# A change to a kernel

A Trainium2 kernel in raw Bass. Each change is traced through the code before it is run; then its result is given, and at the end why.

## The inputs

From the reference program:

~~~python
kernel_name = 'mk_conv_attn_hybrid_d4_conv_nchw128_r4_3234c6'
~~~

The reference program's inputs, by name, type and shape:

~~~text
x: float32 [8, 32, 16, 16]
L0_conv_w_off: float32 [18, 32, 3, 3]
L0_conv_b_off: float32 [18]
L0_conv_w_dcn: float32 [32, 32, 3, 3]
L1_conv_conv_w: float32 [16, 32, 3, 3]
L1_conv_bn1_g: float32 [16]
L1_conv_bn1_b: float32 [16]
L1_conv_bn1_m: float32 [16]
L1_conv_bn1_v: float32 [16]
L1_conv_cg1_w: float32 [1, 16, 1, 1]
L1_conv_cg1_b: float32 [1]
L1_conv_cgbn_g: float32 [1]
L1_conv_cgbn_b: float32 [1]
L1_conv_cgbn_m: float32 [1]
L1_conv_cgbn_v: float32 [1]
L1_conv_cg2_w: float32 [16, 1, 1, 1]
L1_conv_cg2_b: float32 [16]
L1_conv_tau: float32 [8, 1, 1]
L2_attn_ln_w: float32 [32]
L2_attn_ln_b: float32 [32]
L2_attn_w_qkv: float32 [32, 384]
L2_attn_w_out: float32 [128, 32]
L2_attn_b_out: float32 [32]
L2_attn_res_w: float32 [8, 1, 33, 1]
L2_ffn_gate_w: float32 [16, 32]
L2_ffn_gate_b: float32 [16]
L2_ffn_weight1: float32 [16, 33, 128]
L2_ffn_weight2: float32 [16, 129, 32]
L3_attn_v_matrix: float32 [4, 8, 1, 32, 32]
L3_attn_q_matrix: float32 [4, 8, 1, 32, 32]
L3_ffn_ffn_w1: float32 [33, 19, 32, 128]
L3_ffn_ffn_b1: float32 [33, 19, 128]
L3_ffn_ffn_w2: float32 [33, 19, 128, 32]
L3_ffn_ffn_b2: float32 [33, 19, 32]
L3_ffn_wq: float32 [33, 19, 32, 32]
L3_ffn_wk: float32 [33, 19, 32, 32]
L3_ffn_wv: float32 [33, 19, 32, 32]
L3_ffn_wo: float32 [33, 19, 32, 32]
L3_ffn_attn_mask: bool [33, 19]
L3_ffn_ffn_mask: bool [33, 19]
~~~

## The kernel

This version passes the check below. Parts that the changes do not touch are left out, as marked.

~~~python
from contextlib import ExitStack
import numpy as np
import concourse.bass as bass
from concourse import mybir
from concourse.alu_op_type import AluOpType as ALU
F32 = mybir.dt.float32
I32 = mybir.dt.int32
U32 = mybir.dt.uint32
ACT = mybir.ActivationFunctionType
AX = mybir.AxisListType
B, C, HH, WW = 8, 32, 16, 16
N = HH * WW
P = 128
BI, BG, PT = 4, 2, 2
KK = 9
NOFF = 2 * KK
CH = 16
HEADS, DH, LM = 8, 16, 16
PINV = 6
KRES = 33
EXP, HID = 16, 128
LAYERS, LHEADS = 4, 8
LAG = 4
NB, NOPS = 33, 19
PLACES = (3, 3, 4)
NONE = 4096
SMALL = 16 * 2
LATE = 16 * 10
# ... lines 29 to 36 left out
CST = {}
_at = 0
for _n, _k in (("ident", P), ("flip", P), ("mask4", BI), ("mask8", HEADS), ("base", PT * NOFF),
               ("eye32", C), ("iota", 16), ("rep16", P), ("mask16", P), ("swap", P), ("dft", 2 * 3 * N), ("eye16", 16)):
    CST[_n] = (_at, _at + _k)
    _at += _k
CST_COLS = _at
CST_EARLY = CST["dft"][0]
PAR = ("bn_g", "bn_b", "bn_m", "bn_v", "cg2_w", "cg2_b", "cg1_w", "cg1_b", "cgbn_g", "cgbn_b", "cgbn_m",
       "cgbn_v", "tau", "gate_b")
ROWS = {"b_off": (0, NOFF), "b_out": (NOFF, NOFF + C)}
ROW_COLS = NOFF + C
TOEP_PAD = 512
REC_A = HID + 4 * C + 1
REC_B = C + 1
SEMS = (
# ... lines 53 to 58 left out
    "qk_mm", "q_ev", "k_ev", "pool_in", "lk_mm", "lk_ev", "ql_bd", "kl_bd", "v_mm", "v_ev", "sim2_mm",
    "sim3_mm", "a3_max", "a3_exp", "a3T_mm", "a3T_ev", "w3_mm", "w3_ev", "sim1_mm", "a1_sub", "a1_exp",
    "a1_norm", "a1_sum", "a1T_mm", "a1T_ev", "res_mm", "res_ev", "a2_sub", "a2_exp", "x_bd", "xT_mm", "xT_ev",
    "xc_mm", "xc_ev", "y0_mm", "w0_set", "v_new", "vq", "y_bd", "t_sum",
    "cr_in", "cr_max", "pi_mm", "t_ready", "w2_mm", "w2_ev", "w2_evD",
    "oT_mm", "oT_ev", "ao_mm", "ao_ev",
    "lg_mm", "lg_max", "lg_exp", "topk", "mT_mm", "mT_ev", "pl_mm", "pl_ev", "hid_mm", "hid_ev", "hidT_ev", "eo_mm",
    "eo_ev", "eoT_mm", "eo_bd", "moe_mm",
# ... lines 67 to 74 left out
FFT_MM = {"featT": 1, "f2": 2, "cg": 3, "gT": 4, "inv": 5}
FFT_EV = {"featT": 1, "f2": 2, "gT": 3}
class Own:
    def __init__(self, eng, sem):
        self.eng, self.sem, self.n = eng, sem, 0
    def link(self, ins):
        self.n += 1
        ins.then_inc(self.sem, 1)
        self.eng.wait_ge(self.sem, self.n)
    def restart(self):
        self.eng.sem_clear(self.sem)
        self.n = 0
def build(nc, x, cst, w32, par, rows, toep, w_out, moe_w1, moe_w2, moe_b2, am, fm, keys, rec_a, rec_b, out):
    ctx = ExitStack()
    with ctx:
        def sb(name, cols, dt=F32, parts=P):
            return ctx.enter_context(nc.sbuf_tensor(name, [parts, cols], dt))[:, :]
        S = {n: ctx.enter_context(nc.semaphore(n)) for n in SEMS}
        ps = [ctx.enter_context(nc.psum_tensor(f"ps{i}", [P, 512], F32))[:, :] for i in range(8)]
        xC = sb("xC", 512)
        cstb = sb("cstb", CST_COLS)
# ... lines 96 to 104 left out
        def cst_(n):
            return cstb[:, CST[n][0]:CST[n][1]]
        def w32_(n):
            return w32b[:, W32[n][0]:W32[n][1]]
        def par_(n):
            return parb[:, PAR.index(n):PAR.index(n) + 1]
        def row_(n):
            return rowb[:, ROWS[n][0]:ROWS[n][1]]
        ident, mask4, mask8, iota = cst_("ident"), cst_("mask4"), cst_("mask8"), cst_("iota")
        dft = cst_("dft").rearrange("p (t n) -> p t n", t=PT)
        arena = sb("arena", 20480)
        def ar(at, cols):
            return arena[:, at:at + cols]
# ... lines 118 to 129 left out
        small = sb("small", 512)
        T = sb("T", 512)
# ... lines 132 to 137 left out
        GS = ar(0, 4608).rearrange("p (g t b k o) -> p g t b k o", g=BG, t=PT, b=BI, k=KK)
        hat = ar(4608, 4608).rearrange("p (t b k a q) -> p t b k a q", t=PT, b=B, k=KK, a=2)
        ST = ar(9216, 4096).rearrange("p (c t y x) -> p c t y x", c=B, t=PT, y=HH)
        SQ = ar(13312, 4096).rearrange("p (c q n) -> p c q n", c=B, q=PT)
# ... lines 142 to 152 left out
        cg = sb("cg", N)
        qT, kT, V, a1, a1T, a3, a3T, res, oT = (ar(2048 * i, 2048) for i in range(9))
        toepb = sb("toepb", HEADS * 384).rearrange("p (h n) -> p h n", h=HEADS)
        ql_bd, kl_bd, bdXT, bdX, bdY, w3_bd = (
            sb(n, 1024).rearrange("p (b h m) -> p b h m", b=B, h=HEADS)
            for n in ("ql_bd", "kl_bd", "bdXT", "bdX", "bdY", "w3_bd"))
        bdZ = bdX
        res_st = scr.rearrange("p (j n) -> p j n", j=BG * PT)
        w2_bd = kT[:, 0:1024].rearrange("p (b h m) -> p b h m", b=B, h=HEADS)
        ql, kl, XM = (sb(n, P).rearrange("p (b m) -> p b m", b=B) for n in ("ql", "kl", "XM"))
        pU1, pU2, pV, pVq = (a3[:, 256 * i:256 * i + 256].rearrange("p (b m) -> p b m", b=B) for i in range(4))
        XTc = a3[:, 1024:1024 + P].rearrange("p (b m) -> p b m", b=B)
        xpool = sb("xpool", BG * LM)
        xpool_bd = sb("xpool_bd", P)
        qkv_bd = ar(16384, 3 * BI * P).rearrange("p (w b n) -> p w b n", w=3, b=BI)
# ... lines 168 to 175 left out
        ZT_, ZC = sb("ZT_", 512), sb("ZC", 512)
# ... lines 177 to 200 left out
        def expand16(compact):
            return compact.unsqueeze(2).to_broadcast([P, compact.shape[1], HEADS, 16])
        def mask8_for(nb):
            return mask8.unsqueeze(1).unsqueeze(3).to_broadcast([P, nb, HEADS, 16])
        def window(buf, g, y0, x0, rows):
            return buf[:, g, y0:y0 + rows, x0:x0 + WW]
        def arr3(a, k):
            return a.rearrange("p (j k) -> p j k", k=k)
        def norm_std(n):
            return small[:, 208:224] if n == 2 else small[:, 64:80]
        def settled(eng):
            eng.sem_inc(S["passed"], 1)
# ... lines 213 to 229 left out
        def _(sp):
            sp.dma_start(xC.rearrange("p (g n) -> p g n", g=BG),
                         x.rearrange("(g b) c n -> (b c) g n", g=BG)).then_inc(S["x_in"], 16)
            sp.dma_start(cstb[:, 0:CST_EARLY], cst[:, 0:CST_EARLY]).then_inc(S["cst_in"], 16)
            sp.dma_start(rowb, rows.partition_broadcast(P)).then_inc(S["par_in"], 16)
            sp.dma_start(parb, par.unsqueeze(0).to_broadcast([B, CH, len(PAR)])).then_inc(S["par_in"], 16)
            sp.dma_start(cstb[:, CST_EARLY:CST_COLS], cst[:, CST_EARLY:CST_COLS]).then_inc(S["late_in"], 16)
            sp.dma_start(w32b[:, W32_EARLY:W32_COLS], w32[:, W32_EARLY:W32_COLS].unsqueeze(0)
                         .to_broadcast([BI, C, W32_COLS - W32_EARLY])).then_inc(S["late_in"], 16)
            sp.dma_start(toepb, bass.AP(tensor=toep.tensor, offset=0, ap=[[1, P], [TOEP_PAD, HEADS], [1, 384]])
                         ).then_inc(S["late_in"], 16)
            sp.dma_start(woutb, w_out).then_inc(S["late_in"], 16)
            sp.dma_start(w1b.rearrange("d (e h) -> d e h", e=EXP), moe_w1).then_inc(S["late_in"], 16)
            sp.dma_start(w2b.rearrange("h (e o) -> h e o", e=EXP), moe_w2).then_inc(S["late_in"], 16)
            sp.dma_start(b2b, moe_b2).then_inc(S["late_in"], 16)
            sp.dma_start(maskb, am).then_inc(S["late_in"], 16)
            sp.dma_start(flagb, fm).then_inc(S["late_in"], 16)
            sp.wait_ge(S["off_mm"], BG)
            sp.dma_start(keyb, keys).then_inc(S["late_in"], 16)
            def fetch(last_used):
                k = sp.value_load(keyi[0:1, 0:1], min_val=0, max_val=2 * NONE)
                with sp.If(k < NONE):
                    rec = nc.s_assert_within(sp.snap(k // 4), 0, NB * NOPS - 1, skip_runtime_bounds_check_because=
                                             "a key below NONE is an active step's, so its record exists")
                    if last_used is not None:
                        sp.wait_ge(S["w_used"], last_used)
                        settled(sp)
                    sp.dma_start(recA, rec_a[bass.ds(rec, 1), :, :].to_broadcast([BI, C, REC_A])
                                 ).then_inc(S["w_in"], 16)
                    sp.dma_start(recB, rec_b[bass.ds(rec, 1), :, :].rearrange("a c n -> (a c) n")
                                 ).then_inc(S["w_in"], 16)
                with sp.Else():
                    sp.wait_ge(S["out_ready"], 1)
                    sp.dma_start(out.rearrange("(g b) c n -> (b c) g n", g=BG),
                                 outC.rearrange("p (g n) -> p g n", g=BG)).then_inc(S["out_st"], 16)
            def step(n, k):
                sp.sem_inc(S["op_read"], 1)
                sp.wait_ge(S["op_ev"], n + 2)
                settled(sp)
                fetch(n + 1)
            sp.wait_ge(S["op_ev"], 1)
            fetch(None)
            routed(sp, step)
            sp.wait_ge(S["out_st"], 16)
# ... lines 274 to 296 left out
            nc.gpsimd.tensor_scalar(cgw, cst_("mask16"), par_("cg1_w"), None, ALU.mult).then_inc(S["pool_bd"], 1)
# ... lines 298 to 317 left out
            nc.gpsimd.tensor_tensor(ql_bd, expand16(ql), mask8_for(B), ALU.mult).then_inc(S["ql_bd"], 1)
            pool.wait_ge(S["ct_in"], 1)
            nc.gpsimd.tensor_tensor(T, T, t0, ALU.add).then_inc(S["t_sum"], 1)
# ... lines 321 to 355 left out
            def step(n, k):
                pool.sem_inc(S["op_read"], 1)
                pool.wait_ge(S["op_ev"], n + 2)
                settled(pool)
                add_if_last(n + 2)
# ... lines 361 to 365 left out
        def _(pe):
            mm = nc.tensor.matmul
            tr = nc.tensor.transpose
            def to_C(src, bank, n):
                for g in range(BG):
                    for t in range(PT):
                        c0 = (t * B + g * BI) * C
                        last = tr(ps[bank][:, (g * PT + t) * P:(g * PT + t + 1) * P], src[:, c0:c0 + P], ident)
                last.then_inc(n, 1)
            pe.wait_ge(S["xn"], 2 * BG)
            pe.wait_ge(S["pool_bd"], 1)
            for g in range(BG):
                for k in range(KK):
                    last = mm(ps[g][0:BI * NOFF, 0:N], off_bd[:, k, :, :], window(xnp, g, k // 3, k % 3, 16),
                              start=(k == 0), stop=(k == KK - 1))
# ... lines 381 to 399 left out
            pe.wait_ge(S["pool_zero"], 2)
            for g in range(BG):
                mm(ps[4 + g][:, 0:N], zeros, xn[:, 0:N], start=True, stop=False)
            pe.sem_inc(S["dcn_mm"], BG)
            pe.sem_inc(S["tr"], B)
            def transposes(k, g):
                for c in range(g * BI, g * BI + BI):
                    pe.wait_ge(S["prod"], k * B + c + 1)
                    pe.wait_ge(S["s_ev"], k * B + c + 1)
                    for q in range(PT):
                        for t in range(PT):
                            last = tr(ps[c % BI][:, (q * PT + t) * P:(q * PT + t + 1) * P],
                                      ST[:, c, t, q * 8:q * 8 + 8, :], ident)
                    last.then_inc(S["tr"], 1)
            def products(k, g):
                pe.wait_ge(S["gst"], k * BG + g + 1)
                pe.wait_ge(S["s_ev"], k * B + (g + 2) * BI)
                for q in range(PT):
                    for bi in range(BI):
                        last = mm(ps[4 + g][32 * bi:32 * bi + 32, 0:N], Gst[:, g, q, bi, :],
                                  SQ[:, g * BI + bi, q, :], start=False, stop=False, skip_group_check=True)
                last.then_inc(S["dcn_mm"], 1)
# ... lines 422 to 431 left out
            products(KK - 1, 1)
            for g in range(BG):
                mm(ps[4 + g][:, 0:N], zeros, xn[:, 0:N], start=False, stop=True).then_inc(S["dcn_mm"], 1)
            pe.wait_ge(S["x1_ready"], BG)
            pe.wait_ge(S["pool_bd"], 4)
            for g in range(BG):
                for k in range(KK):
# ... lines 439 to 457 left out
                    last = tr(ps[0][:, (t * BG + g) * P:(t * BG + g + 1) * P],
                              x1C[:, g * N + t * P:g * N + t * P + P], ident)
            last.then_inc(S["toT_mm"], 1)
            pe.wait_ge(S["gated"], 2)
            for a in range(2):
                for t in range(PT):
                    last = tr(ps[7][:, (a * PT + t) * P:(a * PT + t + 1) * P],
# ... lines 465 to 472 left out
                for t in range(PT):
                    last = tr(ps[1][:, (n * PT + t) * P:(n * PT + t + 1) * P], src[:, t * P:t * P + P], ident)
            last.then_inc(S["toT_mm"], 1)
            pe.wait_ge(S["ct_in"], 1)
            to_C(ln_b, 0, S["ct_mm"])
            pe.wait_ge(S["ct_ev"], 1)
            pe.wait_ge(S["late_in"], LATE)
# ... lines 480 to 518 left out
            for b in range(B):
                last = tr(ps[b // 4][:, (b % 4) * P:(b % 4) * P + P], bdX[:, b, :, :], ident)
            last.then_inc(S["xT_mm"], 1)
            mm(ps[4][:, P:2 * P], cst_("mask16"), XM.rearrange("p b m -> p (b m)"), start=True, stop=True)
            for b in range(B):
                last = mm(ps[4][:, 16 * b:16 * b + 16], bdX[:, b, :, :], cst_("eye16"), start=True, stop=True)
            last.then_inc(S["xc_mm"], 1)
            pe.wait_ge(S["late_in"], LATE)
            Vb = V.rearrange("p (b t n) -> p b t n", b=B, t=PT)
            def residual(t):
                for h in range(HEADS):
                    for s in range(PT):
                        col = (1 - t + s) * P
                        last = mm(ps[2 * t + h // 4][:, (h % 4) * P:(h % 4) * P + P], toepb[:, h, col:col + P],
                                  Vb[:, :, s, h * DH:h * DH + DH], start=(s == 0), stop=(s == PT - 1))
                    if h % 4 == 3:
                        last.then_inc(S["res_mm"], 1)
            pe.wait_ge(S["xT_ev"], 2)
            residual(0)
            pe.wait_ge(S["xc_ev"], 1)
            for b in range(B):
                last = mm(ps[7][:, 16 * b:16 * b + 16], bdXT[:, b, :, :], XTc[:, b, :], start=True, stop=True)
            last.then_inc(S["y0_mm"], 1)
            for bi in range(BI):
                if bi == BI - 1:
                    pe.wait_ge(S["v_new"], 1)
                for g in range(BG):
                    for t in range(PT):
                        c0 = 512 * bi + g * N + t * P
                        last = mm(ps[4 + bi][:, (g * PT + t) * P:(g * PT + t + 1) * P], qT[:, c0:c0 + P],
                                  kl_bd[:, 2 * bi + g, :, :], start=True, stop=True)
                last.then_inc(S["sim1_mm"], 1)
            pe.wait_ge(S["w3_ev"], 1)
            residual(1)
            pe.wait_ge(S["res_ev"], 2)
            def product(bank, half, rhs, lo):
                for j in range(4):
                    b = half * 4 + j
                    last = mm(ps[bank + half][:, 32 * j + lo:32 * j + 32], bdY[:, b, :, :], rhs[:, b, lo:32],
                              start=True, stop=True)
                last.then_inc(S["pi_mm"], 1)
            def pinv_step(it, before_first, before_second, lo):
                before_first(it)
                for half in range(2):
                    pe.wait_ge(S["y_bd"], it * 2 + 1 + half)
                    pe.wait_ge(S["vq"], it * 2 + 1 + half)
                    product(0, half, pVq, lo)
                before_second(it)
                for half in range(2):
                    pe.wait_ge(S["t_ready"], it * 4 + 1 + half)
                    product(2, half, pU1, lo)
                for half in range(2):
                    pe.wait_ge(S["t_ready"], it * 4 + 3 + half)
                    product(0, half, pU2, lo)
            def nothing(it):
                pass
            def turn_residual(it):
                pe.wait_ge(S["gst"], it + KK * BG)
                pe.wait_ge(S["res_ev"], it + 3)
                for j in range(BG * PT):
                    last = mm(ps[4][:, j * P:j * P + P], res_st[:, j, :], cst_("flip"), start=True, stop=True)
                last.then_inc(S["res_mm"], 1)
# ... lines 581 to 585 left out
                        last = tr(ps[4 + bi][:, j * P:j * P + P], a1[:, 512 * bi + j * P:512 * bi + j * P + P],
                                  ident)
                    last.then_inc(S["a1T_mm"], 1)
            pinv_step(0, nothing, lambda it: pe.wait_ge(S["res_ev"], 4), 0)
            pe.wait_ge(S["a1_sub"], BI)
            with pe.Fori(1, PINV - 1) as it:
                pinv_step(it, turn_residual, nothing, 0)
            pinv_step(PINV - 1, transpose_a1, nothing, 16)
            for b in range(B):
                pe.wait_ge(S["y_bd"], 2 * PINV + 1 + b // 4)
                last = mm(ps[b // 4][:, (b % 4) * P:(b % 4) * P + P], bdZ[:, b, :, :], w3_bd[:, b, :, :],
                          start=True, stop=True)
            last.then_inc(S["w2_mm"], 1)
# ... lines 599 to 615 left out
                    last = tr(ps[1][:, (t * BG + g) * P:(t * BG + g + 1) * P],
                              lnC[:, g * N + t * P:g * N + t * P + P], ident)
            last.then_inc(S["ao_mm"], 1)
            pe.wait_ge(S["ct_in"], 2)
            to_C(t0, 3, S["ct_mm"])
            pe.wait_ge(S["ct_ev"], 2)
            pe.wait_ge(S["pool_bd"], 6)
            for g in range(BG):
                last = mm(ps[2][64 * g:64 * g + 64, 0:N], gate_bd, lnC[:, g * N:g * N + N], start=True, stop=True)
            last.then_inc(S["lg_mm"], 1)
            pe.wait_ge(S["topk"], 1)
            for t in range(PT):
                last = tr(ps[3][:, t * P:t * P + P], probs[:, t * P:t * P + P], ident)
            last.then_inc(S["mT_mm"], 1)
# ... lines 630 to 657 left out
            for t in range(PT):
                last = mm(ps[0][:, t * N:t * N + N], probs[:, t * P:t * P + P], eo_bd, start=True, stop=True)
            last.then_inc(S["moe_mm"], 1)
            pe.wait_ge(S["ct_in"], 3)
            for g in range(BG):
                for t in range(PT):
                    c0 = (t * B + g * BI) * C
# ... lines 665 to 668 left out
            VT = w32_("v").rearrange("p (l n) -> p l n", l=LAYERS)
# ... lines 670 to 715 left out
                    last = mm(ps[0][:, c0:c0 + P], ZC[:, g * N + t * P:g * N + t * P + P],
                              m_la[:, g * P:g * P + P], start=True, stop=True)
            last.then_inc(S["la_zm"], 1)
            pe.wait_ge(S["ct_in"], 4)
            to_C(ln_b, 1, S["ct_mm"])
            to_C(T, 0, S["ct_mm"])
            pe.wait_ge(S["ct_ev"], 4)
            pe.wait_ge(S["op_ev"], 1)
            def step(n, k):
                pe.sem_inc(S["op_read"], 1)
# ... lines 726 to 791 left out
                        last = mm(ps[1][32 * bi:32 * bi + 32, :], w2c[:, 0:C], f1[:, 512 * bi:512 * bi + 512],
                                  start=True, stop=True)
                    last.then_inc(S["f2mm"], 1)
                with pe.Else():
                    pe.sem_inc(S["f1_mm"], BI)
                    pe.sem_inc(S["f2mm"], 1)
                    pe.sem_inc(S["tok_mm"], 1)
# ... lines 799 to 805 left out
        def _(act):
            own = Own(act, S["act_own"])
            af = nc.scalar.activation
            def half_of(a, half):
                return a[:, 4 * half:4 * half + 4].rearrange("p b h m -> p (b h m)")
            def ln_std(n):
                act.wait_ge(S["var"], n + 2)
                af(norm_std(n), small[:, 48:64], ACT.Sqrt).then_inc(S["std"], 1)
            def evac_C(bank, dst, n):
                act.wait_ge(S["ct_mm"], n)
                af(dst, ps[bank], ACT.Copy).then_inc(S["ct_ev"], 1)
# ... lines 817 to 888 left out
            for half in range(2):
                af(half_of(bdXT, half), ps[half], ACT.Copy).then_inc(S["xT_ev"], 1)
            act.wait_ge(S["cr_in"], 2)
            af(pV[:, :, 16:32], XM, ACT.Copy, scale=small[:, 34:35]).then_inc(S["w0_set"], 1)
            rr4 = res.rearrange("p (t b h e) -> p t h b e", t=PT, b=B, h=HEADS)
            def residual(n):
                act.wait_ge(S["res_mm"], n + 1)
                af(rr4[:, n // 2, 4 * (n % 2):4 * (n % 2) + 4],
                   ps[n].rearrange("p (h b e) -> p h b e", h=4, b=B), ACT.Copy).then_inc(S["res_ev"], 1)
            def scale_state(half):
                h = slice(4 * half, 4 * half + 4)
                af(pVq[:, h, :], pV[:, h, :], ACT.Copy, scale=0.25).then_inc(S["vq"], 1)
            residual(0)
            residual(1)
            act.wait_ge(S["w0_set"], 1)
            act.wait_ge(S["v_new"], 1)
            for half in range(2):
                scale_state(half)
            for bi in range(BI):
                act.wait_ge(S["a1_sub"], bi + 1)
                v = a1[:, 512 * bi:512 * bi + 512]
                af(v, v, ACT.Exp).then_inc(S["a1_exp"], 1)
            residual(2)
            residual(3)
            def pinv_step(it, before_scaling):
                before_scaling(it)
                for half in range(2):
                    act.wait_ge(S["v_new"], it * 2 + 2 + half)
                    scale_state(half)
            def residual_turned(it):
                act.wait_ge(S["res_mm"], it + 4)
                af(oT.rearrange("p (b n) -> p b n", b=BI)[:, bass.ds(it - 1, 1), :], ps[4].unsqueeze(1),
                   ACT.Copy).then_inc(S["res_ev"], 1)
            pinv_step(0, lambda it: None)
            with act.Fori(1, PINV - 1) as it:
                pinv_step(it, residual_turned)
            for bi in range(BI):
                act.wait_ge(S["a1T_mm"], bi + 1)
                af(a1T[:, 512 * bi:512 * bi + 512], ps[4 + bi], ACT.Copy).then_inc(S["a1T_ev"], 1)
            act.wait_ge(S["w2_mm"], 1)
            af(half_of(w2_bd, 0), ps[0], ACT.Copy).then_inc(S["w2_ev"], 1)
            act.wait_ge(S["ao_mm"], 1)
# ... lines 931 to 956 left out
            def step(n, k):
                act.sem_inc(S["op_read"], 1)
                fl = act.snap(k % 4)
                ffn = act.snap(k % 2)
                with act.If(fl >= 2):
                    act.wait_ge(S["rq_mm"], n * 2 + 2)
                    af(rk, ps[6], ACT.Copy).then_inc(S["rk_ev"], 1)
                    act.wait_ge(S["rv_mm"], n + 1)
                    af(rv, ps[5], ACT.Copy).then_inc(S["rv_ev"], 1)
                    for b in range(B + LAG):
                        if b < B:
                            act.wait_ge(S["sc_max"], n * B + b + 1)
                            for t in range(PT):
                                last = af(pr[:, b * 512 + t * N:b * 512 + t * N + N], ps[b][:, t * N:t * N + N],
                                          ACT.Exp, bias=rmax[:, 2 * b + t:2 * b + t + 1],
                                          accum_out=rsum[:, 2 * b + t:2 * b + t + 1])
                            last.then_inc(S["sc_exp"], 1)
                        if b >= LAG:
                            a = b - LAG
                            act.wait_ge(S["pT_mm"], n * B + a + 1)
                            af(prT[:, a * 512:a * 512 + 512], ps[a], ACT.Copy).then_inc(S["pT_ev"], 1)
                with act.Else():
                    act.sem_inc(S["rk_ev"], 1)
                    act.sem_inc(S["rv_ev"], 1)
                    act.sem_inc(S["sc_exp"], B)
                    act.sem_inc(S["pT_ev"], B)
                with act.If(ffn != 0):
                    act.wait_ge(S["w1_bd"], n + 1)
                    for bi in range(BI):
                        act.wait_ge(S["f1_mm"], n * BI + bi + 1)
                        af(f1[:, 512 * bi:512 * bi + 512], ps[4 + bi], ACT.Relu, bias=w2c[:, C:C + 1]
                           ).then_inc(S["f1_ev"], 1)
                with act.Else():
                    act.sem_inc(S["f1_ev"], BI)
                act.wait_ge(S["op_ev"], n + 2)
                settled(act)
            routed(act, step)
        @block.vector
        def _(dve):
# ... lines 996 to 1013 left out
            def layernorm(src, dst, eps, n):
                centre(src, dst, eps)
                return tt_(arr3(dst, C), arr3(ln_a, C), bc16(scale_of(n)), ALU.mult)
# ... lines 1017 to 1169 left out
                    link(ins)
            link(v_.tensor_reduce(mx, XM, AX.X, ALU.add, apply_absolute_value=True))
            link(v_.tensor_reduce(small[:, 16:17], mx, AX.X, ALU.max))
            dve.wait_ge(S["xc_mm"], 1)
            v_.tensor_reduce(small[:, 17:18], ps[4][:, P:2 * P], AX.X, ALU.max).then_inc(S["cr_in"], 1)
            v_.tensor_copy(flat(XTc), ps[4][:, 0:P]).then_inc(S["xc_ev"], 1)
            dve.wait_ge(S["cr_max"], 1)
            link(tt_(small[:, 34:35], small[:, 32:33], small[:, 33:34], ALU.mult))
            v_.reciprocal(small[:, 34:35], small[:, 34:35]).then_inc(S["cr_in"], 1)
            dve.wait_ge(S["cr_in"], 2)
            def spread(dst, cols, half):
                h = slice(4 * half, 4 * half + 4)
                tt_(dst[:, h], pV[:, h, cols].unsqueeze(2).to_broadcast([P, 4, HEADS, 16]), mask8_for(4), ALU.mult
                    ).then_inc(S["y_bd"], 1)
            dve.wait_ge(S["y0_mm"], 1)
            ts_(pV[:, :, 0:16], ps[7][:, 0:P].rearrange("p (b m) -> p b m", b=B), small[:, 34:35], None, ALU.mult
                ).then_inc(S["v_new"], 1)
            dve.wait_ge(S["v_new"], 1)
            for half in range(2):
                spread(bdY, slice(0, 16), half)
            mx1 = small[:, 384:512]
            def a1_sums(bi):
                dve.wait_ge(S["a1_exp"], bi + 1)
                r = small[:, 256 + 32 * bi:288 + 32 * bi]
                link(v_.tensor_reduce(r, arr3(a1[:, 512 * bi:512 * bi + 512], 16), AX.X, ALU.add))
                v_.reciprocal(r, r).then_inc(S["a1_sum"], 1)
# ... lines 1196 to 1200 left out
                    m.unsqueeze(2).to_broadcast([P, 32, 16]), ALU.subtract).then_inc(S["a1_sub"], 1)
                if bi:
                    a1_sums(bi - 1)
            def pinv_step(it, dst, lo):
                for n, (k, u) in enumerate(((7.0, pU1), (15.0, pU2), (13.0, pV))):
                    for half in range(2):
                        h = slice(4 * half, 4 * half + 4)
                        dve.wait_ge(S["pi_mm"], it * 6 + 1 + 2 * n + half)
                        stt(u[:, h, lo:32], pVq[:, h, lo:32], k,
                            ps[2 * (n % 2) + half][:, 0:P].rearrange("p (b m) -> p b m", b=4)[:, :, lo:32],
                            ALU.mult, ALU.subtract).then_inc(S["t_ready" if n < 2 else "v_new"], 1)
                        if n == 2:
                            dve.wait_ge(S["v_new"], it * 2 + 2 + half)
                            spread(dst, slice(lo, lo + 16), half)
            pinv_step(0, bdY, 0)
            a1_sums(BI - 1)
            own.restart()
            with dve.Fori(1, PINV - 1) as it:
                pinv_step(it, bdY, 0)
            pinv_step(PINV - 1, bdZ, 16)
            dve.wait_ge(S["w2_mm"], 1)
            v_.tensor_copy(w2_bd[:, 4:8], ps[1].rearrange("p (b h e) -> p b h e", b=4, h=HEADS)
                           ).then_inc(S["w2_evD"], 1)
# ... lines 1224 to 1373 left out
def constants():
    c = np.zeros((P, CST_COLS), np.float32)
    p = np.arange(P)
    def put(n, a):
        c[:, CST[n][0]:CST[n][1]] = a.reshape(P, -1)
# ... lines 1379 to 1394 left out
    co, si = np.cos(ang), np.sin(ang)
    d = np.concatenate([co, -si, -co], 1).reshape(PT, P, 3 * N).transpose(1, 0, 2)
    put("dft", d)
    put("eye16", p[:, None] % 16 == np.arange(16))
    return c
def kernel(x, **w):
    from concourse import bacc
    from concourse.bass_utils import run_bass_kernel_spmd
    w = {k: np.asarray(v) for k, v in w.items()}
    def taps(a):
        return a.transpose(1, 2, 3, 0).reshape(C, -1)
    def words(mask):
        return np.pad(mask.view(np.uint8).reshape(1, -1, 1), ((0, 0), (0, 0), (0, 3))).view(np.int32)[:, :, 0]
    arrays = {
        "x": np.ascontiguousarray(np.asarray(x).reshape(B, C, N)),
        "cst": constants(),
        "w32": np.concatenate([
            taps(w["L0_conv_w_off"]), taps(w["L0_conv_w_dcn"]), taps(w["L1_conv_conv_w"]), w["L2_attn_w_qkv"],
            w["L2_ffn_gate_w"].T, np.stack([w["L2_attn_ln_w"], w["L2_attn_ln_b"]], 1),
            w["L3_attn_v_matrix"][:, :, 0].transpose(3, 0, 1, 2).reshape(C, -1),
            w["L3_attn_q_matrix"][:, :, 0].transpose(3, 0, 1, 2).reshape(C, -1)], 1),
        "par": np.stack([
            w["L1_conv_bn1_g"], w["L1_conv_bn1_b"], w["L1_conv_bn1_m"], w["L1_conv_bn1_v"],
            w["L1_conv_cg2_w"].reshape(CH), w["L1_conv_cg2_b"], w["L1_conv_cg1_w"].reshape(CH)]
            + [np.broadcast_to(w["L1_conv_" + n], (CH,)) for n in ("cg1_b", "cgbn_g", "cgbn_b", "cgbn_m", "cgbn_v")]
            + [np.repeat(w["L1_conv_tau"].reshape(-1), 2), w["L2_ffn_gate_b"]], 1),
        "rows": np.concatenate([w["L0_conv_b_off"], w["L2_attn_b_out"]]),
        "toep": np.pad(w["L2_attn_res_w"].reshape(HEADS, KRES),
                       ((0, 0), (2 * P - KRES // 2 - 1, TOEP_PAD - 2 * P + 1 - KRES + KRES // 2))),
        "w_out": w["L2_attn_w_out"],
        "moe_w1": np.ascontiguousarray(w["L2_ffn_weight1"].transpose(1, 0, 2)),
        "moe_w2": np.ascontiguousarray(w["L2_ffn_weight2"][:, :HID].transpose(1, 0, 2)),
        "moe_b2": w["L2_ffn_weight2"][:, HID],
        "am": words(w["L3_ffn_attn_mask"]),
        "fm": words(w["L3_ffn_ffn_mask"]),
        "keys": 4 * np.arange(NB * NOPS, dtype=np.float32).reshape(1, -1),
        "rec_a": np.concatenate([w["L3_ffn_ffn_w1"], w["L3_ffn_wq"], w["L3_ffn_wk"], w["L3_ffn_wv"], w["L3_ffn_wo"],
                                 w["L3_ffn_ffn_b2"][..., None]], -1).reshape(NB * NOPS, C, REC_A),
        "rec_b": np.concatenate([w["L3_ffn_ffn_w2"], w["L3_ffn_ffn_b1"][..., None]], -1
                                ).reshape(NB * NOPS, HID, REC_B),
    }
    arrays = {k: np.ascontiguousarray(a) for k, a in arrays.items()}
    nc = bacc.Bacc("TRN2", target_bir_lowering=False, num_devices=1)
    args = [nc.dram_tensor(k, a.shape, mybir.dt.from_np(a.dtype), kind="ExternalInput").ap()
            for k, a in arrays.items()]
    out = nc.dram_tensor("out", (B, C, N), F32, kind="ExternalOutput").ap()
    build(nc, *args, out)
    r = run_bass_kernel_spmd(nc, [arrays], core_ids=[0])
    return r.results[0]["out"].reshape(B, C, HH, WW)
~~~

## The check

Each version is built for the chip and then run in the instruction-level simulator with its race detector on. The run must end, and the outputs must be finite and agree with the reference within bounds. A version can fail by a data race, a semaphore race, a deadlock, NaN or inf, wrong values, a read of memory that it has not written, or a refusal by the build. The simulator fills memory that was never written with NaN and refuses most reads of bytes that still belong to an earlier tile.

## Change 1, to the kernel above

~~~diff
--- before.py
+++ after.py
@@ -37,7 +37,7 @@
 CST = {}
 _at = 0
 for _n, _k in (("ident", P), ("flip", P), ("mask4", BI), ("mask8", HEADS), ("base", PT * NOFF),
-               ("eye32", C), ("iota", 16), ("rep16", P), ("mask16", P), ("swap", P), ("dft", 2 * 3 * N), ("eye16", 16)):
+               ("eye32", C), ("iota", 16), ("rep16", P), ("mask16", P), ("swap", P), ("dft", 2 * 3 * N)):
     CST[_n] = (_at, _at + _k)
     _at += _k
 CST_COLS = _at
@@ -59,8 +59,8 @@
     "qk_mm", "q_ev", "k_ev", "pool_in", "lk_mm", "lk_ev", "ql_bd", "kl_bd", "v_mm", "v_ev", "sim2_mm",
     "sim3_mm", "a3_max", "a3_exp", "a3T_mm", "a3T_ev", "w3_mm", "w3_ev", "sim1_mm", "a1_sub", "a1_exp",
     "a1_norm", "a1_sum", "a1T_mm", "a1T_ev", "res_mm", "res_ev", "a2_sub", "a2_exp", "x_bd", "xT_mm", "xT_ev",
-    "xc_mm", "xc_ev", "y0_mm", "w0_set", "v_new", "vq", "y_bd", "t_sum",
-    "cr_in", "cr_max", "pi_mm", "t_ready", "w2_mm", "w2_ev", "w2_evD",
+    "y0_mm", "z0_set", "v_new", "y_bd", "yy_mm", "yy_ev", "lin_set", "rest_set", "wy_mm", "t_sum",
+    "cr_in", "cr_max", "w2_mm", "w2_ev", "w2_evD",
     "oT_mm", "oT_ev", "ao_mm", "ao_ev",
     "lg_mm", "lg_max", "lg_exp", "topk", "mT_mm", "mT_ev", "pl_mm", "pl_ev", "hid_mm", "hid_ev", "hidT_ev", "eo_mm",
     "eo_ev", "eoT_mm", "eo_bd", "moe_mm",
@@ -153,15 +153,18 @@
         cg = sb("cg", N)
         qT, kT, V, a1, a1T, a3, a3T, res, oT = (ar(2048 * i, 2048) for i in range(9))
         toepb = sb("toepb", HEADS * 384).rearrange("p (h n) -> p h n", h=HEADS)
-        ql_bd, kl_bd, bdXT, bdX, bdY, w3_bd = (
+        ql_bd, kl_bd, bdXT, bdX, bdY2, w3_bd = (
             sb(n, 1024).rearrange("p (b h m) -> p b h m", b=B, h=HEADS)
-            for n in ("ql_bd", "kl_bd", "bdXT", "bdX", "bdY", "w3_bd"))
+            for n in ("ql_bd", "kl_bd", "bdXT", "bdX", "bdY2", "w3_bd"))
         bdZ = bdX
         res_st = scr.rearrange("p (j n) -> p j n", j=BG * PT)
         w2_bd = kT[:, 0:1024].rearrange("p (b h m) -> p b h m", b=B, h=HEADS)
         ql, kl, XM = (sb(n, P).rearrange("p (b m) -> p b m", b=B) for n in ("ql", "kl", "XM"))
-        pU1, pU2, pV, pVq = (a3[:, 256 * i:256 * i + 256].rearrange("p (b m) -> p b m", b=B) for i in range(4))
-        XTc = a3[:, 1024:1024 + P].rearrange("p (b m) -> p b m", b=B)
+        YV = a3[:, 0:B * 160].rearrange("p (b c) -> p b c", b=B)
+        Yz = YV[:, :, P:P + 32]
+        bdY = YV[:, :, 0:P]
+        pG, pR = (a3[:, 1280 + 256 * i:1536 + 256 * i].rearrange("p (b m) -> p b m", b=B) for i in range(2))
+        pH = kT[:, 1024:1280].rearrange("p (b m) -> p b m", b=B)
         xpool = sb("xpool", BG * LM)
         xpool_bd = sb("xpool_bd", P)
         qkv_bd = ar(16384, 3 * BI * P).rearrange("p (w b n) -> p w b n", w=3, b=BI)
@@ -366,14 +369,21 @@
         def _(pe):
             mm = nc.tensor.matmul
             tr = nc.tensor.transpose
+            def keep_busy(count, lhs=None, rhs=None):
+                for _ in range(count):
+                    mm(ps[7], ident if lhs is None else lhs, cstb[:, 0:512] if rhs is None else rhs,
+                       start=True, stop=True)
             def to_C(src, bank, n):
                 for g in range(BG):
                     for t in range(PT):
                         c0 = (t * B + g * BI) * C
                         last = tr(ps[bank][:, (g * PT + t) * P:(g * PT + t + 1) * P], src[:, c0:c0 + P], ident)
                 last.then_inc(n, 1)
+            pe.wait_ge(S["x_in"], 16)
+            keep_busy(6, xC[:, 0:P], xC)
             pe.wait_ge(S["xn"], 2 * BG)
             pe.wait_ge(S["pool_bd"], 1)
+            pe.wait_ge(S["cst_in"], 16)
             for g in range(BG):
                 for k in range(KK):
                     last = mm(ps[g][0:BI * NOFF, 0:N], off_bd[:, k, :, :], window(xnp, g, k // 3, k % 3, 16),
@@ -400,6 +410,7 @@
             pe.wait_ge(S["pool_zero"], 2)
             for g in range(BG):
                 mm(ps[4 + g][:, 0:N], zeros, xn[:, 0:N], start=True, stop=False)
+            keep_busy(4)
             pe.sem_inc(S["dcn_mm"], BG)
             pe.sem_inc(S["tr"], B)
             def transposes(k, g):
@@ -432,6 +443,7 @@
             products(KK - 1, 1)
             for g in range(BG):
                 mm(ps[4 + g][:, 0:N], zeros, xn[:, 0:N], start=False, stop=True).then_inc(S["dcn_mm"], 1)
+            keep_busy(3)
             pe.wait_ge(S["x1_ready"], BG)
             pe.wait_ge(S["pool_bd"], 4)
             for g in range(BG):
@@ -458,6 +470,7 @@
                     last = tr(ps[0][:, (t * BG + g) * P:(t * BG + g + 1) * P],
                               x1C[:, g * N + t * P:g * N + t * P + P], ident)
             last.then_inc(S["toT_mm"], 1)
+            keep_busy(4)
             pe.wait_ge(S["gated"], 2)
             for a in range(2):
                 for t in range(PT):
@@ -473,6 +486,7 @@
                 for t in range(PT):
                     last = tr(ps[1][:, (n * PT + t) * P:(n * PT + t + 1) * P], src[:, t * P:t * P + P], ident)
             last.then_inc(S["toT_mm"], 1)
+            keep_busy(7)
             pe.wait_ge(S["ct_in"], 1)
             to_C(ln_b, 0, S["ct_mm"])
             pe.wait_ge(S["ct_ev"], 1)
@@ -519,13 +533,28 @@
             for b in range(B):
                 last = tr(ps[b // 4][:, (b % 4) * P:(b % 4) * P + P], bdX[:, b, :, :], ident)
             last.then_inc(S["xT_mm"], 1)
-            mm(ps[4][:, P:2 * P], cst_("mask16"), XM.rearrange("p b m -> p (b m)"), start=True, stop=True)
-            for b in range(B):
-                last = mm(ps[4][:, 16 * b:16 * b + 16], bdX[:, b, :, :], cst_("eye16"), start=True, stop=True)
-            last.then_inc(S["xc_mm"], 1)
+            mm(ps[4][:, 0:P], cst_("mask16"), XM.rearrange("p b m -> p (b m)"), start=True, stop=True
+               ).then_inc(S["xT_mm"], 1)
+            for half in range(2):
+                pe.wait_ge(S["xT_ev"], half + 1)
+                for j in range(4):
+                    b = half * 4 + j
+                    last = mm(ps[half][:, j * P:j * P + P], bdXT[:, b, :, :], bdXT[:, b, :, :],
+                              start=True, stop=True)
+                last.then_inc(S["y0_mm"], 1)
+            pe.wait_ge(S["cr_in"], 1)
+            for bi in range(BI):
+                for g in range(BG):
+                    for t in range(PT):
+                        c0 = 512 * bi + g * N + t * P
+                        last = mm(ps[4 + bi][:, (g * PT + t) * P:(g * PT + t + 1) * P], qT[:, c0:c0 + P],
+                                  kl_bd[:, 2 * bi + g, :, :], start=True, stop=True)
+                last.then_inc(S["sim1_mm"], 1)
             pe.wait_ge(S["late_in"], LATE)
             Vb = V.rearrange("p (b t n) -> p b t n", b=B, t=PT)
-            def residual(t):
+            pe.wait_ge(S["y_bd"], 2)
+            pe.wait_ge(S["w3_ev"], 1)
+            for t in range(PT):
                 for h in range(HEADS):
                     for s in range(PT):
                         col = (1 - t + s) * P
@@ -533,43 +562,22 @@
                                   Vb[:, :, s, h * DH:h * DH + DH], start=(s == 0), stop=(s == PT - 1))
                     if h % 4 == 3:
                         last.then_inc(S["res_mm"], 1)
-            pe.wait_ge(S["xT_ev"], 2)
-            residual(0)
-            pe.wait_ge(S["xc_ev"], 1)
-            for b in range(B):
-                last = mm(ps[7][:, 16 * b:16 * b + 16], bdXT[:, b, :, :], XTc[:, b, :], start=True, stop=True)
-            last.then_inc(S["y0_mm"], 1)
-            for bi in range(BI):
-                if bi == BI - 1:
-                    pe.wait_ge(S["v_new"], 1)
-                for g in range(BG):
-                    for t in range(PT):
-                        c0 = 512 * bi + g * N + t * P
-                        last = mm(ps[4 + bi][:, (g * PT + t) * P:(g * PT + t + 1) * P], qT[:, c0:c0 + P],
-                                  kl_bd[:, 2 * bi + g, :, :], start=True, stop=True)
-                last.then_inc(S["sim1_mm"], 1)
-            pe.wait_ge(S["w3_ev"], 1)
-            residual(1)
-            pe.wait_ge(S["res_ev"], 2)
-            def product(bank, half, rhs, lo):
-                for j in range(4):
-                    b = half * 4 + j
-                    last = mm(ps[bank + half][:, 32 * j + lo:32 * j + 32], bdY[:, b, :, :], rhs[:, b, lo:32],
-                              start=True, stop=True)
-                last.then_inc(S["pi_mm"], 1)
-            def pinv_step(it, before_first, before_second, lo):
-                before_first(it)
-                for half in range(2):
-                    pe.wait_ge(S["y_bd"], it * 2 + 1 + half)
-                    pe.wait_ge(S["vq"], it * 2 + 1 + half)
-                    product(0, half, pVq, lo)
-                before_second(it)
-                for half in range(2):
-                    pe.wait_ge(S["t_ready"], it * 4 + 1 + half)
-                    product(2, half, pU1, lo)
-                for half in range(2):
-                    pe.wait_ge(S["t_ready"], it * 4 + 3 + half)
-                    product(0, half, pU2, lo)
+            pe.wait_ge(S["z0_set"], 1)
+            def pinv_step(it, meanwhile):
+                for q in range(4):
+                    pe.wait_ge(S["y_bd"], it * 4 + 3 + q)
+                    for j in range(2):
+                        b = 2 * q + j
+                        last = mm(ps[q][:, 160 * j:160 * j + 160], bdY[:, b, :], YV[:, b, :], start=True, stop=True)
+                    last.then_inc(S["yy_mm"], 1)
+                meanwhile(it)
+                for q in range(4):
+                    pe.wait_ge(S["yy_ev"], it * 4 + 1 + q)
+                    pe.wait_ge(S["rest_set"], it * 4 + 1 + q)
+                    for j in range(2):
+                        last = mm(ps[q][:, 320 + 64 * j:384 + 64 * j], bdY2[:, 2 * q + j, :, :],
+                                  pG[:, 2 * q:2 * q + 2, :], start=True, stop=True)
+                    last.then_inc(S["wy_mm"], 1)
             def nothing(it):
                 pass
             def turn_residual(it):
@@ -586,13 +594,14 @@
                         last = tr(ps[4 + bi][:, j * P:j * P + P], a1[:, 512 * bi + j * P:512 * bi + j * P + P],
                                   ident)
                     last.then_inc(S["a1T_mm"], 1)
-            pinv_step(0, nothing, lambda it: pe.wait_ge(S["res_ev"], 4), 0)
+            pe.wait_ge(S["res_ev"], 4)
+            pinv_step(0, nothing)
             pe.wait_ge(S["a1_sub"], BI)
             with pe.Fori(1, PINV - 1) as it:
-                pinv_step(it, turn_residual, nothing, 0)
-            pinv_step(PINV - 1, transpose_a1, nothing, 16)
+                pinv_step(it, turn_residual)
+            pinv_step(PINV - 1, transpose_a1)
             for b in range(B):
-                pe.wait_ge(S["y_bd"], 2 * PINV + 1 + b // 4)
+                pe.wait_ge(S["y_bd"], 4 * PINV + 3 + b // 2)
                 last = mm(ps[b // 4][:, (b % 4) * P:(b % 4) * P + P], bdZ[:, b, :, :], w3_bd[:, b, :, :],
                           start=True, stop=True)
             last.then_inc(S["w2_mm"], 1)
@@ -616,6 +625,7 @@
                     last = tr(ps[1][:, (t * BG + g) * P:(t * BG + g + 1) * P],
                               lnC[:, g * N + t * P:g * N + t * P + P], ident)
             last.then_inc(S["ao_mm"], 1)
+            keep_busy(5)
             pe.wait_ge(S["ct_in"], 2)
             to_C(t0, 3, S["ct_mm"])
             pe.wait_ge(S["ct_ev"], 2)
@@ -623,6 +633,7 @@
             for g in range(BG):
                 last = mm(ps[2][64 * g:64 * g + 64, 0:N], gate_bd, lnC[:, g * N:g * N + N], start=True, stop=True)
             last.then_inc(S["lg_mm"], 1)
+            keep_busy(4)
             pe.wait_ge(S["topk"], 1)
             for t in range(PT):
                 last = tr(ps[3][:, t * P:t * P + P], probs[:, t * P:t * P + P], ident)
@@ -658,6 +669,7 @@
             for t in range(PT):
                 last = mm(ps[0][:, t * N:t * N + N], probs[:, t * P:t * P + P], eo_bd, start=True, stop=True)
             last.then_inc(S["moe_mm"], 1)
+            keep_busy(5)
             pe.wait_ge(S["ct_in"], 3)
             for g in range(BG):
                 for t in range(PT):
@@ -716,9 +728,11 @@
                     last = mm(ps[0][:, c0:c0 + P], ZC[:, g * N + t * P:g * N + t * P + P],
                               m_la[:, g * P:g * P + P], start=True, stop=True)
             last.then_inc(S["la_zm"], 1)
+            keep_busy(5)
             pe.wait_ge(S["ct_in"], 4)
             to_C(ln_b, 1, S["ct_mm"])
             to_C(T, 0, S["ct_mm"])
+            keep_busy(8)
             pe.wait_ge(S["ct_ev"], 4)
             pe.wait_ge(S["op_ev"], 1)
             def step(n, k):
@@ -792,6 +806,7 @@
                         last = mm(ps[1][32 * bi:32 * bi + 32, :], w2c[:, 0:C], f1[:, 512 * bi:512 * bi + 512],
                                   start=True, stop=True)
                     last.then_inc(S["f2mm"], 1)
+                    keep_busy(3)
                 with pe.Else():
                     pe.sem_inc(S["f1_mm"], BI)
                     pe.sem_inc(S["f2mm"], 1)
@@ -889,42 +904,49 @@
             for half in range(2):
                 af(half_of(bdXT, half), ps[half], ACT.Copy).then_inc(S["xT_ev"], 1)
             act.wait_ge(S["cr_in"], 2)
-            af(pV[:, :, 16:32], XM, ACT.Copy, scale=small[:, 34:35]).then_inc(S["w0_set"], 1)
+            af(Yz[:, :, 16:32], XM, ACT.Copy, scale=small[:, 34:35]).then_inc(S["z0_set"], 1)
+            for half in range(2):
+                act.wait_ge(S["y0_mm"], half + 1)
+                af(bdY[:, 4 * half:4 * half + 4], ps[half].rearrange("p (b n) -> p b n", b=4), ACT.Copy,
+                   scale=small[:, 34:35]).then_inc(S["y_bd"], 1)
             rr4 = res.rearrange("p (t b h e) -> p t h b e", t=PT, b=B, h=HEADS)
             def residual(n):
                 act.wait_ge(S["res_mm"], n + 1)
                 af(rr4[:, n // 2, 4 * (n % 2):4 * (n % 2) + 4],
                    ps[n].rearrange("p (h b e) -> p h b e", h=4, b=B), ACT.Copy).then_inc(S["res_ev"], 1)
-            def scale_state(half):
-                h = slice(4 * half, 4 * half + 4)
-                af(pVq[:, h, :], pV[:, h, :], ACT.Copy, scale=0.25).then_inc(S["vq"], 1)
-            residual(0)
-            residual(1)
-            act.wait_ge(S["w0_set"], 1)
-            act.wait_ge(S["v_new"], 1)
-            for half in range(2):
-                scale_state(half)
+            def linear_term(it, q):
+                act.wait_ge(S["v_new"], it * 4 + 2 + q)
+                af(pH[:, 2 * q:2 * q + 2], Yz[:, 2 * q:2 * q + 2], ACT.Copy, scale=3.25).then_inc(S["lin_set"], 1)
             for bi in range(BI):
                 act.wait_ge(S["a1_sub"], bi + 1)
                 v = a1[:, 512 * bi:512 * bi + 512]
                 af(v, v, ACT.Exp).then_inc(S["a1_exp"], 1)
-            residual(2)
-            residual(3)
-            def pinv_step(it, before_scaling):
-                before_scaling(it)
-                for half in range(2):
-                    act.wait_ge(S["v_new"], it * 2 + 2 + half)
-                    scale_state(half)
+                residual(bi)
+            act.wait_ge(S["z0_set"], 1)
+            for q in range(4):
+                linear_term(0, q)
+            def pinv_step(it, meanwhile, last_one):
+                for q in range(4):
+                    act.wait_ge(S["yy_mm"], it * 4 + 1 + q)
+                    af(bdY2[:, 2 * q:2 * q + 2].rearrange("p b h m -> p b (h m)"),
+                       ps[q][:, 0:320].rearrange("p (b c) -> p b c", b=2)[:, :, 0:P], ACT.Copy
+                       ).then_inc(S["yy_ev"], 1)
+                meanwhile(it)
+                if not last_one:
+                    for q in range(4):
+                        linear_term(it + 1, q)
             def residual_turned(it):
                 act.wait_ge(S["res_mm"], it + 4)
                 af(oT.rearrange("p (b n) -> p b n", b=BI)[:, bass.ds(it - 1, 1), :], ps[4].unsqueeze(1),
                    ACT.Copy).then_inc(S["res_ev"], 1)
-            pinv_step(0, lambda it: None)
+            def a1_transposed(it):
+                for bi in range(BI):
+                    act.wait_ge(S["a1T_mm"], bi + 1)
+                    af(a1T[:, 512 * bi:512 * bi + 512], ps[4 + bi], ACT.Copy).then_inc(S["a1T_ev"], 1)
+            pinv_step(0, lambda it: None, False)
             with act.Fori(1, PINV - 1) as it:
-                pinv_step(it, residual_turned)
-            for bi in range(BI):
-                act.wait_ge(S["a1T_mm"], bi + 1)
-                af(a1T[:, 512 * bi:512 * bi + 512], ps[4 + bi], ACT.Copy).then_inc(S["a1T_ev"], 1)
+                pinv_step(it, residual_turned, False)
+            pinv_step(PINV - 1, a1_transposed, True)
             act.wait_ge(S["w2_mm"], 1)
             af(half_of(w2_bd, 0), ps[0], ACT.Copy).then_inc(S["w2_ev"], 1)
             act.wait_ge(S["ao_mm"], 1)
@@ -1170,23 +1192,24 @@
                     link(ins)
             link(v_.tensor_reduce(mx, XM, AX.X, ALU.add, apply_absolute_value=True))
             link(v_.tensor_reduce(small[:, 16:17], mx, AX.X, ALU.max))
-            dve.wait_ge(S["xc_mm"], 1)
-            v_.tensor_reduce(small[:, 17:18], ps[4][:, P:2 * P], AX.X, ALU.max).then_inc(S["cr_in"], 1)
-            v_.tensor_copy(flat(XTc), ps[4][:, 0:P]).then_inc(S["xc_ev"], 1)
+            dve.wait_ge(S["xT_mm"], 2)
+            v_.tensor_reduce(small[:, 17:18], ps[4][:, 0:P], AX.X, ALU.max).then_inc(S["cr_in"], 1)
             dve.wait_ge(S["cr_max"], 1)
             link(tt_(small[:, 34:35], small[:, 32:33], small[:, 33:34], ALU.mult))
             v_.reciprocal(small[:, 34:35], small[:, 34:35]).then_inc(S["cr_in"], 1)
             dve.wait_ge(S["cr_in"], 2)
-            def spread(dst, cols, half):
+            for half in range(2):
+                dve.wait_ge(S["y_bd"], half + 1)
                 h = slice(4 * half, 4 * half + 4)
-                tt_(dst[:, h], pV[:, h, cols].unsqueeze(2).to_broadcast([P, 4, HEADS, 16]), mask8_for(4), ALU.mult
-                    ).then_inc(S["y_bd"], 1)
-            dve.wait_ge(S["y0_mm"], 1)
-            ts_(pV[:, :, 0:16], ps[7][:, 0:P].rearrange("p (b m) -> p b m", b=B), small[:, 34:35], None, ALU.mult
-                ).then_inc(S["v_new"], 1)
+                ins = v_.tensor_reduce(Yz[:, h, 0:16], bdY[:, h].rearrange("p b (h m) -> p b m h", h=HEADS), AX.X,
+                                       ALU.add)
+                if half:
+                    ins.then_inc(S["v_new"], 1)
+                else:
+                    link(ins)
             dve.wait_ge(S["v_new"], 1)
-            for half in range(2):
-                spread(bdY, slice(0, 16), half)
+            dve.sem_inc(S["v_new"], 4)
+            dve.sem_inc(S["y_bd"], 4)
             mx1 = small[:, 384:512]
             def a1_sums(bi):
                 dve.wait_ge(S["a1_exp"], bi + 1)
@@ -1201,23 +1224,31 @@
                     m.unsqueeze(2).to_broadcast([P, 32, 16]), ALU.subtract).then_inc(S["a1_sub"], 1)
                 if bi:
                     a1_sums(bi - 1)
+            a1_sums(BI - 1)
             def pinv_step(it, dst, lo):
-                for n, (k, u) in enumerate(((7.0, pU1), (15.0, pU2), (13.0, pV))):
-                    for half in range(2):
-                        h = slice(4 * half, 4 * half + 4)
-                        dve.wait_ge(S["pi_mm"], it * 6 + 1 + 2 * n + half)
-                        stt(u[:, h, lo:32], pVq[:, h, lo:32], k,
-                            ps[2 * (n % 2) + half][:, 0:P].rearrange("p (b m) -> p b m", b=4)[:, :, lo:32],
-                            ALU.mult, ALU.subtract).then_inc(S["t_ready" if n < 2 else "v_new"], 1)
-                        if n == 2:
-                            dve.wait_ge(S["v_new"], it * 2 + 2 + half)
-                            spread(dst, slice(lo, lo + 16), half)
+                for q in range(4):
+                    b2 = slice(2 * q, 2 * q + 2)
+                    yv = ps[q][:, 0:320].rearrange("p (b c) -> p b c", b=2)[:, :, P:P + 32]
+                    dve.wait_ge(S["yy_mm"], it * 4 + 1 + q)
+                    stt(pG[:, b2], Yz[:, b2], 7.0, yv, ALU.mult, ALU.subtract)
+                    dve.wait_ge(S["lin_set"], it * 4 + 1 + q)
+                    stt(pR[:, b2], yv, -3.75, pH[:, b2], ALU.mult, ALU.add).then_inc(S["rest_set"], 1)
+                for q in range(4):
+                    b2 = slice(2 * q, 2 * q + 2)
+                    wy = ps[q][:, 320:512].rearrange("p (b c) -> p b c", b=2)[:, :, 0:32]
+                    dve.wait_ge(S["wy_mm"], it * 4 + 1 + q)
+                    dve.wait_ge(S["rest_set"], it * 4 + 1 + q)
+                    stt(Yz[:, b2], wy, 0.25, pR[:, b2], ALU.mult, ALU.add).then_inc(S["v_new"], 1)
+                    dve.wait_ge(S["v_new"], it * 4 + 6 + q)
+                    tt_(dst[:, b2].rearrange("p b (h m) -> p b h m", h=HEADS),
+                        Yz[:, b2, lo:lo + 16].unsqueeze(2).to_broadcast([P, 2, HEADS, 16]), mask8_for(2), ALU.mult
+                        ).then_inc(S["y_bd"], 1)
+            dve.wait_ge(S["z0_set"], 1)
             pinv_step(0, bdY, 0)
-            a1_sums(BI - 1)
             own.restart()
             with dve.Fori(1, PINV - 1) as it:
                 pinv_step(it, bdY, 0)
-            pinv_step(PINV - 1, bdZ, 16)
+            pinv_step(PINV - 1, bdZ.rearrange("p b h m -> p b (h m)"), 16)
             dve.wait_ge(S["w2_mm"], 1)
             v_.tensor_copy(w2_bd[:, 4:8], ps[1].rearrange("p (b h e) -> p b h e", b=4, h=HEADS)
                            ).then_inc(S["w2_evD"], 1)
@@ -1395,7 +1426,6 @@
     co, si = np.cos(ang), np.sin(ang)
     d = np.concatenate([co, -si, -co], 1).reshape(PT, P, 3 * N).transpose(1, 0, 2)
     put("dft", d)
-    put("eye16", p[:, None] % 16 == np.arange(16))
     return c
 def kernel(x, **w):
     from concourse import bacc
~~~

### Trace

1. The diff in order.
- `CST` loses `eye16`; its `put` goes too.
- `SEMS` drops `xc_mm`, `xc_ev`, `w0_set`, `vq`, `pi_mm`, `t_ready` and adds `z0_set`, `yy_mm`, `yy_ev`, `lin_set`, `rest_set`, `wy_mm`.
- `bdY2` takes the old `bdY` allocation. `YV`, `pG`, `pR` lie in `a3`, and `pH` in `kT[1024:1280]`.
- PE: `keep_busy` matmuls into `ps[7]`; y0 into `ps[0]`, `ps[1]`; sim1 earlier; residuals later; a new `pinv_step` on `ps[0..3]`.
- ACT: initial `bdY`, `linear_term`, copies of Y², exps interleaved with residuals.
- DVE: compact Y by a reduction, `sem_inc` of two semaphores, new updates; `a1_sums(BI - 1)` moved up.

2. Layout. `YV` is 8*160 = 1280 columns, `pG` 1280:1536, `pR` 1536:1792, inside the 2048 of `a3`. `w2_bd` ends at `kT` column 1024, where `pH` starts. With `eye16` gone, `CST_EARLY` is still 736, so `cstb[:, 0:512]` lies in the early DMA.

3. Is the algebra kept? G = 7V - YV, R = 3.25V - 3.75YV, new V = 0.25 Y²G + R. That expands to 0.25(13V - 15YV + 7Y²V - Y³V), the old nested form. `bdY` serves as its own transposed operand. Its start is `bdXT.T @ bdXT`, which is symmetric, and polynomials of it stay symmetric. The old start, `bdXT.T @ XTc`, was the same product in compact form. The reduction over h in `"p b (h m) -> p b m h"` gives that compact form, since off-diagonal blocks are zero.

4. PSUM columns for q. The first product fills 0:160 and 160:320, with Y² first and YV in the last 32. The second writes 320:384 for j=0 and 384:448 for j=1, each against both batches' G. The reader splits 320:512 into two rows of 96 and takes 320:352 and 416:448. These are batch 0 by matrix 0 and batch 1 by matrix 1. The columns are right and nothing unwritten is read.

5. Starting counts. ACT raises `y_bd` to 2. DVE waits for 1 and 2, reduces, raises `v_new` to 1, waits for it, and adds 4 to each: `v_new` = 5, `y_bd` = 6. PE at it=0 waits for `y_bd` 3 to 6, which only the `sem_inc` can meet, after both halves of `Yz` landed (half 0 through `link`). Columns 16:32 are covered by `z0_set` on PE, ACT and DVE.

6. Middle and last trips. At it=2 PE waits for `y_bd` 11..14; trips 0 and 1 bring 6 to 14. At it=5 the waits are 23..26. The final products wait for 27 + b//2, up to 30 = 6 + 24. `v_new` after q is 6+4it+q, as waited. `lin_set` gets 4 before the steps and 4 in each of trips 0 to 4, total 24; DVE's last wait is 24. `yy_mm`, `yy_ev`, `rest_set` and `wy_mm` end at 24. The counts agree.

7. Can a buffer be overwritten early?
- `bdY` is rewritten after `wy_mm`, behind every yy product on PE, whose matmuls complete in program order.
- `bdY2` is rewritten after the next `yy_mm`, behind the previous wy products.
- `pH` is rewritten after `v_new`, behind DVE's read of it for `pR`. `Yz` is updated after DVE waited on `lin_set`.
- `pG` carries no increment, but `pR` follows it on DVE, a strict FIFO queue, and carries `rest_set`.
- DVE's read-backs of `pR` and `Yz` each have a wait.
No unordered pair remains.

8. Banks at the boundaries. y0 overwrites `ps[half]` after `xT_ev`. sim1 takes `ps[4]` after `cr_in` 1, the increment of DVE's read of `ps[4][:, 0:P]`. Residuals enter `ps[0..3]` after `y_bd` 2 and `w3_ev`; the steps enter after `res_ev` 4. The final product at b=0 enters `ps[0]` at `y_bd` 27, past DVE's wy read of q=0; b=4 enters `ps[1]` at 29, past q=1. wy writes into `ps[q]` wait for both `yy_ev` and `rest_set`, so neither reader overlaps them.

9. ACT and DVE share `ps[q]`: both wait only for `yy_mm`, and then ACT copies columns 0:288 in two runs while DVE reads the YV columns. Is that a fault? The bytes are disjoint and neither access writes, so it is no memory race. The Trainium skill's PSUM page, however, says that reads by two engines on one bank and quadrant at once raise `PSUM_COLLISION` on the chip. The check here is the simulator with its race detector; whether it reports two reads is not shown. This stays the open risk.

10. Deadlock from the interleaving? ACT exps bi, then waits for `res_mm` bi+1. PE issues all sim1 first, then residuals after `y_bd` 2, which ACT raised before this loop, and `w3_ev`, whose producer is left out. The old PE also waited for `w3_ev` before its second residual group. DVE's a1 work needs only sim1 and exps. `a1_sums(BI - 1)` needs exp 3, which needs residuals 0 to 2, and PE sends those without needing DVE's later work. No cycle appears in the printed lines. `own.restart` still follows every linked wait.

11. Last trip's transposes. PE issues yy, `transpose_a1` (left out), then wy. ACT issues the four `yy_ev`, then the a1T copies, whose banks 4 to 7 are apart from 0 to 3. `turn_residual` at it=1 needs `res_ev` 4, reached. Its `ps[4]` is behind `a1_sub` 4.

12. `keep_busy` on `ps[7]`. In the layer step PE has used all `f1`, so ACT's Relu read of `ps[7]` must be over; the exact wait is left out. The first use waits for `x_in`, and the `cst_in` wait precedes the uses of `ident`. The call before `gated` precedes the transposes into `ps[7]`. The call of 7 follows the transposes of data derived from them, though the intermediate lines are left out. After `ao_mm` the a1T copy is behind the attention chain. All are start and stop groups whose results nobody reads. No overlap is shown.

13. Operand legality. Each `stt` has one PSUM input, the output widths 160 and 64 stay in one bank, and ACT and DVE write fp32 to SBUF. The removed `xc_ev` wait is replaced by `cr_in` 1.

14. Weighing. The counts, columns and algebra all close. The riskiest new access is the wy write into `ps[q]` beside two readers, closed by the waits on `yy_ev` and `rest_set`. What remains is the double read of step 9 and the unseen users of `ps[7]`. The forecast is a pass, with a PSUM bank conflict as the likeliest alternative.

Verdict before the run: it passes the check (chance of passing: 74 in 100).

### Result

The version failed with a data race.

~~~text
PsumBankConflict: PSUM bank conflict (core 0): Activation READ(ps0) and the earlier DVE READ(ps0) both use PSUM bank 0, partitions 0-31, and nothing orders them: the earlier instruction is DVE instruction #205 and engine Activation is only synchronized with DVE instructions through #199.
Prior Instruction I-2980 : DVE TensorScalarPtr wait:S[lin_set]>=1 out=[dt.float32@arena_set+11776:[[20480, 128], [1, 64]]] in=[dt.float32@ps0_set+128:[[512, 128], [160, 2], [1, 32]], -3.75, dt.float32@arena_set+3072:[[20480, 128], [1, 64]]] op0=AluOpType.mult reverse0=False op1=AluOpType.add reverse1=False apply_transpose=False is_tensor_scalar_addr=False is_scalar_tensor_tensor=True is_tensor_tensor_scan=False negate_second_output=False  update:S[rest_set]++1
Current Instruction I-1979 : ACT Activation wait:S[yy_mm]>=1 out=[dt.float32@bdY2_set:[[1024, 128], [1, 256]]] in=[dt.float32@ps0_set:[[512, 128], [160, 2], [1, 128]], 0, 1, 0] func=ActivationFunctionType.Copy  update:S[yy_ev]++1
~~~

## Trying a fix

Step 9 found this fault. The message pairs ACT's `yy_ev` copy of `ps0` (I-1979) with DVE's `pR` read (I-2980, instruction #205); ACT is synchronized with DVE only through #199. With ACT and DVE both reading `ps[q]`, a repair must order both DVE reads against ACT's; waiting on `yy_ev` reuses an existing count.

~~~diff
--- before.py
+++ after.py
@@ -1230,5 +1230,5 @@
                     b2 = slice(2 * q, 2 * q + 2)
                     yv = ps[q][:, 0:320].rearrange("p (b c) -> p b c", b=2)[:, :, P:P + 32]
-                    dve.wait_ge(S["yy_mm"], it * 4 + 1 + q)
+                    dve.wait_ge(S["yy_ev"], it * 4 + 1 + q)
                     stt(pG[:, b2], Yz[:, b2], 7.0, yv, ALU.mult, ALU.subtract)
                     dve.wait_ge(S["lin_set"], it * 4 + 1 + q)
~~~

DVE now reads `ps[q]` only after ACT's copy, which itself follows `yy_mm`. ACT's next copy follows DVE's reads through `y_bd` and PE's `yy_mm`. The counts match PE's own `yy_ev` waits, and ACT's copy needs no `rest_set`, so no cycle appears. The main remaining risk is a later fault that this one hid, likeliest a `keep_busy` write to `ps[7]` beside a reader in left-out lines. Chance of passing: 77 in 100.

The patched version passed the check.

The pass confirms that ordering DVE's reads of each bank behind ACT's copy removes the conflict, and that no other fault stops this check; the patched version was not run on a chip. The patch cures the fault. It gives up the overlap of the two readers on one bank; ACT and DVE may still read different banks at once. Making ACT's copy wait for `rest_set` instead would be another place; that was not run.

## Why change 1 failed

The rule goes by bank and 32-partition quadrant, not by column, and it counts reads against reads; the Trainium skill's PSUM page gives it. On a chip, that page measured ScalarE reads overlapping VectorE reads there: `PSUM_COLLISION`, and mostly wrong data for the readers. Before the change ACT's `pinv_step` read none of banks 0 to 3: it scaled `pV` from SBUF.

The trace in hindsight. The forecast was wrong. Step 9 found the exact pair and cited the PSUM rule, but left it as an open risk because "whether it reports two reads is not shown". The check's failure list names a data race without exempting reads, and the cited rule includes them. DVE's later wait on `lin_set` does not help either: ACT raises the counts it asks for before that trip's copies. The pair should have ranked first in step 14, where the pass was given 74.

Step 7 closed with "No unordered pair remains", which is too broad: it did not consider reads against reads. Step 8 cleared the wy write against both readers but never asked about the readers against each other.

The counts recount correctly: `y_bd` 11 to 14 at it=2, 27 to 30 at the end, and `lin_set` 24.

To carry over. When a change lets two of PE, ACT and DVE access one quadrant of a PSUM bank, reads included, look for a chain of semaphores that orders the two accesses, directly or through another engine; disjoint columns and read-only access do not close a conflict on the same bank and quadrant.
